# Rescheduling of the convolution, the SSD pair steps and the start-up loads, with work moved between the Pool, Activation, Vector and SP queues

A Trainium2 kernel in raw Bass for eight cores, reviewed for correctness before it was run.

## The reference

~~~python
import numpy as np
import jax
import jax.numpy as jnp
def _softmax(x, axis=-1):
    return jax.nn.softmax(x, axis=axis)
def _gelu(x):
    return jax.nn.gelu(x, approximate=True)
def _silu(x):
    return jax.nn.silu(x)
def _sigmoid(x):
    return jax.nn.sigmoid(x)
def _layernorm(x, axis=-1, eps=1e-5):
    m = jnp.mean(x, axis=axis, keepdims=True)
    v = jnp.var(x, axis=axis, keepdims=True)
    return (x - m) / jnp.sqrt(v + eps)
def _scatter_add(tgt, idx, src, axis=0):
    return tgt.at[idx].add(src)
def _segment_sum(src, seg, n):
    return jax.ops.segment_sum(src, seg, n)
kernel_name = 'mk_macaron_d1_jaxref_1024_5980af'
def setup_inputs(seed: int = 0):
    np.random.seed(seed)
    _w = jnp.asarray
    def _L0_attn_setup():
        import jax, jax.numpy as jnp
        import numpy as np
        D_MODEL, EXPAND, D_STATE, D_CONV, HEADDIM = (1024, 2, 64, 4, 64)
        D_INNER = EXPAND * D_MODEL
        NHEADS = D_INNER // HEADDIM
        CONV_DIM = D_INNER + 2 * D_STATE
        D_IN_PROJ = 2 * D_INNER + 2 * D_STATE + NHEADS
        EPS = 1e-05
        def _layernorm(x, w, b):
            mu = jnp.mean(x, axis=-1, keepdims=True)
            var = jnp.mean(jnp.square(x - mu), axis=-1, keepdims=True)
            return (x - mu) * jax.lax.rsqrt(var + EPS) * w + b
        def _mamba2(x, in_proj_w, conv_w, conv_b, dt_bias, A_log, D, norm_w, out_proj_w):
            Bt, L, _ = x.shape
            zxbcdt = x @ in_proj_w.T
            z = zxbcdt[..., :D_INNER]
            xBC = zxbcdt[..., D_INNER:D_INNER + CONV_DIM]
            dt = jax.nn.softplus(zxbcdt[..., D_INNER + CONV_DIM:] + dt_bias)
            xp = jnp.pad(xBC, ((0, 0), (D_CONV - 1, 0), (0, 0)))
            conv = conv_b
            for k in range(D_CONV):
                conv = conv + xp[:, k:k + L, :] * conv_w[:, k]
            xBC = jax.nn.silu(conv)
            xs = xBC[..., :D_INNER].reshape(Bt, L, NHEADS, HEADDIM)
            Bm = xBC[..., D_INNER:D_INNER + D_STATE]
            Cm = xBC[..., D_INNER + D_STATE:]
            A = -jnp.exp(A_log)
            def step(h, inp):
                x_t, dt_t, B_t, C_t = inp
                dA = jnp.exp(dt_t * A)
                h = h * dA[:, :, None, None] + (dt_t[:, :, None] * x_t)[..., None] * B_t[:, None, None, :]
                y = jnp.einsum('bhpn,bn->bhp', h, C_t)
                return (h, y)
            h0 = jnp.zeros((Bt, NHEADS, HEADDIM, D_STATE), x.dtype)
            xsT = jnp.moveaxis(xs, 1, 0)
            dtT = jnp.moveaxis(dt, 1, 0)
            BT = jnp.moveaxis(Bm, 1, 0)
            CT = jnp.moveaxis(Cm, 1, 0)
            _, ys = jax.lax.scan(step, h0, (xsT, dtT, BT, CT))
            y = jnp.moveaxis(ys, 0, 1) + xs * D[None, None, :, None]
            y = y.reshape(Bt, L, D_INNER)
            y = y * jax.nn.silu(z)
            y = y * jax.lax.rsqrt(jnp.mean(jnp.square(y), axis=-1, keepdims=True) + EPS) * norm_w
            return y @ out_proj_w.T
        key = jax.random.key(seed)
        ks = jax.random.split(key, 16)
        s = 0.02
        inp = {'x': jax.random.normal(ks[0], (2, 2048, D_MODEL), jnp.float32), 'ln1_w': jnp.ones((D_MODEL,), jnp.float32), 'ln1_b': jnp.zeros((D_MODEL,), jnp.float32), 'in_proj_w': jax.random.normal(ks[1], (D_IN_PROJ, D_MODEL), jnp.float32) * s, 'conv_w': jax.random.normal(ks[2], (CONV_DIM, D_CONV), jnp.float32) * 0.3, 'conv_b': jnp.zeros((CONV_DIM,), jnp.float32), 'dt_bias': jnp.log(jnp.expm1(jnp.exp(jax.random.uniform(ks[3], (NHEADS,), jnp.float32, jnp.log(0.001), jnp.log(0.1))))), 'A_log': jnp.log(jax.random.uniform(ks[4], (NHEADS,), jnp.float32, 1.0, 16.0)), 'D': jnp.ones((NHEADS,), jnp.float32), 'norm_w': jnp.ones((D_INNER,), jnp.float32), 'out_proj_w': jax.random.normal(ks[5], (D_MODEL, D_INNER), jnp.float32) * s, 'ln2_w': jnp.ones((D_MODEL,), jnp.float32), 'ln2_b': jnp.zeros((D_MODEL,), jnp.float32), 'mlp_w1': jax.random.normal(ks[6], (4 * D_MODEL, D_MODEL), jnp.float32) * s, 'mlp_b1': jnp.zeros((4 * D_MODEL,), jnp.float32), 'mlp_w2': jax.random.normal(ks[7], (D_MODEL, 4 * D_MODEL), jnp.float32) * s, 'mlp_b2': jnp.zeros((D_MODEL,), jnp.float32)}
        return inp
    _L0_attn_in = _L0_attn_setup()
    def _L0_ffn_setup():
        import jax, jax.numpy as jnp
        import numpy as np
        B, S, D_MODEL, D_FF = (4, 2048, 1024, 4096)
        def _quantum_transform(hidden, theta, w_real, w_imag):
            imag = w_imag * jnp.sin(theta + hidden * 0.1)
            quantum_phase = jnp.cos(theta) * w_real + jnp.sin(theta) * w_imag
            return hidden + quantum_phase * imag * 0.1
        key = jax.random.key(seed)
        ks = jax.random.split(key, 8)
        return {'x': jax.random.normal(ks[0], (B, S, D_MODEL), dtype=jnp.float32), 'W1': jax.random.normal(ks[1], (D_MODEL, D_FF), dtype=jnp.float32) * (1.0 / np.sqrt(D_MODEL)), 'b1': jnp.zeros((D_FF,), dtype=jnp.float32), 'quantum_phases': jax.random.normal(ks[2], (D_FF,), dtype=jnp.float32) * (2.0 * np.pi), 'quantum_weights_real': jax.random.normal(ks[3], (D_FF,), dtype=jnp.float32) * 0.1, 'quantum_weights_imag': jax.random.normal(ks[4], (D_FF,), dtype=jnp.float32) * 0.1, 'W2': jax.random.normal(ks[5], (D_FF, D_MODEL), dtype=jnp.float32) * (1.0 / np.sqrt(D_FF)), 'b2': jnp.zeros((D_MODEL,), dtype=jnp.float32)}
    _L0_ffn_in = _L0_ffn_setup()
    _d = {
        "L0_attn_x": _L0_attn_in["x"],
        "L0_attn_ln1_w": _L0_attn_in["ln1_w"],
        "L0_attn_ln1_b": _L0_attn_in["ln1_b"],
        "L0_attn_in_proj_w": _L0_attn_in["in_proj_w"],
        "L0_attn_conv_w": _L0_attn_in["conv_w"],
        "L0_attn_conv_b": _L0_attn_in["conv_b"],
        "L0_attn_dt_bias": _L0_attn_in["dt_bias"],
        "L0_attn_A_log": _L0_attn_in["A_log"],
        "L0_attn_D": _L0_attn_in["D"],
        "L0_attn_norm_w": _L0_attn_in["norm_w"],
        "L0_attn_out_proj_w": _L0_attn_in["out_proj_w"],
        "L0_attn_ln2_w": _L0_attn_in["ln2_w"],
        "L0_attn_ln2_b": _L0_attn_in["ln2_b"],
        "L0_attn_mlp_w1": _L0_attn_in["mlp_w1"],
        "L0_attn_mlp_b1": _L0_attn_in["mlp_b1"],
        "L0_attn_mlp_w2": _L0_attn_in["mlp_w2"],
        "L0_attn_mlp_b2": _L0_attn_in["mlp_b2"],
        "L0_ffn_W1": _L0_ffn_in["W1"],
        "L0_ffn_b1": _L0_ffn_in["b1"],
        "L0_ffn_quantum_phases": _L0_ffn_in["quantum_phases"],
        "L0_ffn_quantum_weights_real": _L0_ffn_in["quantum_weights_real"],
        "L0_ffn_quantum_weights_imag": _L0_ffn_in["quantum_weights_imag"],
        "L0_ffn_W2": _L0_ffn_in["W2"],
        "L0_ffn_b2": _L0_ffn_in["b2"],
    }
    _x0 = _d["L0_attn_x"]
    _d["L0_attn_x"] = jax.random.normal(jax.random.fold_in(jax.random.key(seed), 1), (16, 2048, 1024), dtype=_x0.dtype)
    del _x0
    return _d
def reference(L0_attn_x, L0_attn_ln1_w, L0_attn_ln1_b, L0_attn_in_proj_w, L0_attn_conv_w, L0_attn_conv_b, L0_attn_dt_bias, L0_attn_A_log, L0_attn_D, L0_attn_norm_w, L0_attn_out_proj_w, L0_attn_ln2_w, L0_attn_ln2_b, L0_attn_mlp_w1, L0_attn_mlp_b1, L0_attn_mlp_w2, L0_attn_mlp_b2, L0_ffn_W1, L0_ffn_b1, L0_ffn_quantum_phases, L0_ffn_quantum_weights_real, L0_ffn_quantum_weights_imag, L0_ffn_W2, L0_ffn_b2):
    def _L0_attn_ref(x, ln1_w, ln1_b, in_proj_w, conv_w, conv_b, dt_bias, A_log, D, norm_w, out_proj_w, ln2_w, ln2_b, mlp_w1, mlp_b1, mlp_w2, mlp_b2):
        import jax, jax.numpy as jnp
        import numpy as np
        D_MODEL, EXPAND, D_STATE, D_CONV, HEADDIM = (1024, 2, 64, 4, 64)
        D_INNER = EXPAND * D_MODEL
        NHEADS = D_INNER // HEADDIM
        CONV_DIM = D_INNER + 2 * D_STATE
        D_IN_PROJ = 2 * D_INNER + 2 * D_STATE + NHEADS
        EPS = 1e-05
        def _layernorm(x, w, b):
            mu = jnp.mean(x, axis=-1, keepdims=True)
            var = jnp.mean(jnp.square(x - mu), axis=-1, keepdims=True)
            return (x - mu) * jax.lax.rsqrt(var + EPS) * w + b
        def _mamba2(x, in_proj_w, conv_w, conv_b, dt_bias, A_log, D, norm_w, out_proj_w):
            Bt, L, _ = x.shape
            zxbcdt = x @ in_proj_w.T
            z = zxbcdt[..., :D_INNER]
            xBC = zxbcdt[..., D_INNER:D_INNER + CONV_DIM]
            dt = jax.nn.softplus(zxbcdt[..., D_INNER + CONV_DIM:] + dt_bias)
            xp = jnp.pad(xBC, ((0, 0), (D_CONV - 1, 0), (0, 0)))
            conv = conv_b
            for k in range(D_CONV):
                conv = conv + xp[:, k:k + L, :] * conv_w[:, k]
            xBC = jax.nn.silu(conv)
            xs = xBC[..., :D_INNER].reshape(Bt, L, NHEADS, HEADDIM)
            Bm = xBC[..., D_INNER:D_INNER + D_STATE]
            Cm = xBC[..., D_INNER + D_STATE:]
            A = -jnp.exp(A_log)
            def step(h, inp):
                x_t, dt_t, B_t, C_t = inp
                dA = jnp.exp(dt_t * A)
                h = h * dA[:, :, None, None] + (dt_t[:, :, None] * x_t)[..., None] * B_t[:, None, None, :]
                y = jnp.einsum('bhpn,bn->bhp', h, C_t)
                return (h, y)
            h0 = jnp.zeros((Bt, NHEADS, HEADDIM, D_STATE), x.dtype)
            xsT = jnp.moveaxis(xs, 1, 0)
            dtT = jnp.moveaxis(dt, 1, 0)
            BT = jnp.moveaxis(Bm, 1, 0)
            CT = jnp.moveaxis(Cm, 1, 0)
            _, ys = jax.lax.scan(step, h0, (xsT, dtT, BT, CT))
            y = jnp.moveaxis(ys, 0, 1) + xs * D[None, None, :, None]
            y = y.reshape(Bt, L, D_INNER)
            y = y * jax.nn.silu(z)
            y = y * jax.lax.rsqrt(jnp.mean(jnp.square(y), axis=-1, keepdims=True) + EPS) * norm_w
            return y @ out_proj_w.T
        res = x
        h = _layernorm(x, ln1_w, ln1_b)
        h = _mamba2(h, in_proj_w, conv_w, conv_b, dt_bias, A_log, D, norm_w, out_proj_w)
        x = res + h
        res = x
        h = _layernorm(x, ln2_w, ln2_b)
        h = jax.nn.gelu(h @ mlp_w1.T + mlp_b1, approximate=False) @ mlp_w2.T + mlp_b2
        return res + h
    def _L0_ffn_ref(x, W1, b1, quantum_phases, quantum_weights_real, quantum_weights_imag, W2, b2):
        import jax, jax.numpy as jnp
        import numpy as np
        B, S, D_MODEL, D_FF = (4, 2048, 1024, 4096)
        def _quantum_transform(hidden, theta, w_real, w_imag):
            imag = w_imag * jnp.sin(theta + hidden * 0.1)
            quantum_phase = jnp.cos(theta) * w_real + jnp.sin(theta) * w_imag
            return hidden + quantum_phase * imag * 0.1
        hidden = jnp.einsum('bsd,df->bsf', x, W1) + b1
        q = _quantum_transform(hidden, quantum_phases, quantum_weights_real, quantum_weights_imag)
        act = jax.nn.relu(q)
        return jnp.einsum('bsf,fd->bsd', act, W2) + b2
    x = L0_attn_x
    x = x + 0.5 * _L0_ffn_ref(_layernorm(x, axis=-1), L0_ffn_W1, L0_ffn_b1, L0_ffn_quantum_phases, L0_ffn_quantum_weights_real, L0_ffn_quantum_weights_imag, L0_ffn_W2, L0_ffn_b2)
    x = x + _L0_attn_ref(_layernorm(x, axis=-1), L0_attn_ln1_w, L0_attn_ln1_b, L0_attn_in_proj_w, L0_attn_conv_w, L0_attn_conv_b, L0_attn_dt_bias, L0_attn_A_log, L0_attn_D, L0_attn_norm_w, L0_attn_out_proj_w, L0_attn_ln2_w, L0_attn_ln2_b, L0_attn_mlp_w1, L0_attn_mlp_b1, L0_attn_mlp_w2, L0_attn_mlp_b2)
    x = x + 0.5 * _L0_ffn_ref(_layernorm(x, axis=-1), L0_ffn_W1, L0_ffn_b1, L0_ffn_quantum_phases, L0_ffn_quantum_weights_real, L0_ffn_quantum_weights_imag, L0_ffn_W2, L0_ffn_b2)
    return x
~~~

## The kernel before

This version passed the check below.

Parts that the change does not touch are left out, as marked.

~~~python
import math
import numpy as np
import concourse.bass as bass
import concourse.mybir as mybir
from concourse.bass_utils import run_bass_kernel_spmd
F32 = mybir.dt.float32
F16 = mybir.dt.float16
AF = mybir.ActivationFunctionType
ALU = mybir.AluOpType
D = 1024
DI = 2048
NPAIR = 16
DFF = 4096
LSEQ = 2048
T = 4096
TT = 512
NT = T // TT
EPS = 1e-5
NCORE = 8
NCH = 35
XW = 516
NSLOT = 5
KC = 32
KD = 40
MASKED = -30000.0
PI_HI = 3.140625
PI_LO = math.pi - 3.140625
RND = 12582912.0
PCOL = {}
# ... lines 30 to 35 left out
NPRM = _c
# ... lines 37 to 41 left out
class Prog:
# ... lines 43 to 47 left out
    def sem(self, name):
        return Sem(self.nc.alloc_semaphore(name), name)
    def emit(self, e, fn, after=(), sem=None, amt=1, mark=True):
        need = {}
        for tok in after:
# ... lines 53 to 66 left out
        return tok
    def dma(self, e, out, in_, after, sem):
        return self.emit(e, lambda g: g.dma_start(out=out, in_=in_), after, sem, 16)
    def finalize(self, blk):
# ... lines 71 to 102 left out
def build_program():
    nc = bass.Bass("TRN2", target_bir_lowering=False)
    dram = lambda n, sh, dt, k="Internal": nc.dram_tensor(n, sh, dt, kind=k).ap()
# ... lines 106 to 122 left out
    B = Prog(nc)
    sb = lambda n, sh, dt: nc.alloc_sbuf_tensor(n, sh, dt)
    actb = sb("actb", [128, 32 * TT], F16)
    zx = sb("zx", [128, 16 * TT + 18 * XW], F16)
    X = [sb(f"X{i}", [128, 8 * TT], F16) for i in range(4)]
    H = [sb(f"H{i}", [128, 8 * TT], F16) for i in range(2)]
    wslot = [sb(f"w{i}", [128, 2048], F16) for i in range(NSLOT)]
    L = sb("L", [128, 4096], F16)
    R = [sb(f"R{i}", [128, 512], F16) for i in range(2)]
    RE = [sb(f"RE{i}", [128, 512], F16) for i in range(2)]
# ... lines 133 to 160 left out
    pbank = [nc.alloc_psum_tensor(f"pb{i}", [128, 512], F32) for i in range(8)]
# ... lines 162 to 166 left out
    P = lambda n, c=0: prm[:, PCOL[n][0] + c:PCOL[n][0] + c + 1]
    PW = lambda n: prm[:, PCOL[n][0]:PCOL[n][0] + PCOL[n][1]]
# ... lines 169 to 186 left out
    def tr(out, in_, iden, after=(), mark=False):
        return B.emit("pe", lambda e: e.transpose(out, in_, iden), after, mark=mark)
    def act(out, in_, func, after=(), bias=0.0, scale=1.0):
        if func == AF.Copy or (func in (AF.Square, AF.Exp, AF.Silu) and isinstance(bias, float)):
            return B.emit("act", lambda e: e.activation(out, in_, func, scale=scale), after)
# ... lines 192 to 196 left out
    def tt(out, a, b, op, after=()):
        return B.emit("dve", lambda e: e.tensor_tensor(out, a, b, op), after)
    def stt(out, a, s, b, o0, o1, after=()):
        return B.emit("dve", lambda e: e.scalar_tensor_tensor(out, a, s, b, o0, o1), after)
    def cp(out, in_, after=(), eng="dve"):
        return B.emit(eng, lambda e: e.tensor_copy(out, in_), after)
    def fill(out, v, after=(), eng="dve"):
        return B.emit(eng, lambda e: e.memset(out, v), after)
    agenda = {}
    state = {"pos": 0}
    def at(pos, fn, *args):
        assert pos > state["pos"], (pos, state["pos"])
        agenda.setdefault(pos, []).append((fn, args))
# ... lines 210 to 215 left out
    y_c2 = B.sem("y_c2")
    t_prm = B.dma("sp", prm[:, :], c_prm, (), y_c)
    t_cst = B.dma("sp", iden32[:, :], c_iden[0:64, 0:64], (), y_c2)
    B.dma("pool", iden16[:, :], c_iden, (), g_c)
    t_id16 = B.dma("pool", neg[:, :], c_low, (), g_c)
    xsem = [B.sem(f"x_ld{i}") for i in range(4)]
    xfree = [()] * 4
    tok = {}
    def load_x(key, t, src, slot):
        assert xfree[slot] is not None
        tok[key] = B.dma("pool", X[slot][:, :], src, xfree[slot], xsem[slot])
        xfree[slot] = None
    ttile = lambda d, t: d[:, t * 8 * TT:(t + 1) * 8 * TT]
    stage = [actb[:, i * 8192:(i + 1) * 8192].bitcast(F32) for i in range(2)]
    xst = [B.sem(f"x_st{i}") for i in range(16)]
    t_xst = {}
    for tl in range(2):
        for c in range(8):
            t_xst[(tl, c)] = B.dma("sp", ch(stage[tl], c), ch(ttile(xin, tl), c), (), xst[tl * 8 + c])
    v_ones = fill(ones16[:, :], 1.0)
    fill(epsc, EPS)
# ... lines 237 to 241 left out
    for buf in [BT2] + dxb:
        fill(buf[:, :], 0.0)
    t = ts(pxa, PW("th"), 1.0 / math.pi, RND, ALU.mult, ALU.add, (t_prm,))
    t = ts(pxa, pxa, -RND, None, ALU.add, after=(t,))
    t = stt(pxb, pxa, -PI_HI, PW("th"), ALU.mult, ALU.add, (t,))
    t = stt(pxb, pxa, -PI_LO, pxb, ALU.mult, ALU.add, (t,))
    t_r = t
    a1 = act(pxc, pxb, AF.Sin, (t_r,), scale=0.5)
    a2 = act(pxd, pxb, AF.Sin, scale=1.0)
    a3 = act(Aneg, P("al"), AF.Exp, (t_prm, t))
    t = stt(sbias, PW("b1"), 0.1, pxb, ALU.mult, ALU.add, (t,))
    t = tt(pxa, pxc, pxc, ALU.mult, (a1,))
    t = ts(pxa, pxa, -2.0, 1.0, ALU.mult, ALU.add, (t,))
    t = tt(pxa, pxa, PW("wr"), ALU.mult, (t,))
    t2 = tt(pxc, pxd, PW("wi"), ALU.mult, (a2,))
    t = tt(pxa, pxa, pxc, ALU.add, (t2,))
    t = stt(Kc, pxa, 0.1, PW("wi"), ALU.mult, ALU.mult, (t,))
    ts(Aneg, Aneg, -1.0, None, ALU.mult, after=(a3,))
    t_prep = ts(hb2, PW("b2"), 0.5, None, ALU.mult)
    NUNIT = {"f1": 16, "f2": 16, "ip": 18, "op": 8, "m1": 16, "m2": 16}
    phases = [("F", 1, (0, 1)), ("F", 1, (2, 3)), ("F", 1, (4, 5)), ("IP", 0),
              ("F", 1, (6,)), ("F", 1, (7,))]
    for p in range(NT):
        phases.append(("OP", p))
        phases.append(("IP", p + 1) if p + 1 < NT else ("F", 2, (0,)))
        phases.append(("M", p))
    phases += [("F", 2, (1, 2)), ("F", 2, (3, 4)), ("F", 2, (5, 6)), ("F", 2, (7,))]
# ... lines 269 to 271 left out
    for phs in phases:
# ... lines 273 to 276 left out
        elif phs[0] == "M":
            ks = ("m1", "m2")
            n += 512
        elif phs[0] == "IP":
            ks = ("ip",)
            n += 280
        else:
            ks = ("op",)
            n += 128
        for k in ks:
            units += [(k, i) for i in range(NUNIT[k])]
    wsem = [B.sem(f"w_ld{i}") for i in range(NSLOT)]
    wcsem = [B.sem(f"w_cast{i}") for i in range(NSLOT)]
    wbsem = [B.sem(f"w_wb{i}") for i in range(NSLOT)]
    incache = {}
    loaded = {}
    wstate = {"next": 0, "use": 0}
    def load_unit(after):
        i = wstate["next"]
        if i >= len(units):
            return
        wstate["next"] += 1
        k, u = units[i]
        s = i % NSLOT
        cols = min(2048, wsrc[k].shape[1] - u * 2048)
        sl = wslot[s][:, 0:cols]
        part = slice(u * 2048, u * 2048 + cols)
        if (k, u) in incache:
            loaded[i] = B.dma("sp", sl, cache[k][:, part], tuple(after) + tuple(incache[(k, u)]), wsem[s])
        else:
            loaded[i] = B.dma("pool", sl, wsrc[k][:, part], after, wcsem[s])
            incache[(k, u)] = (B.dma("sp", cache[k][:, part], sl, (loaded[i],), wbsem[s]),)
    def unit(k, u):
        i = wstate["use"]
        assert units[i] == (k, u), (units[i], k, u)
        wstate["use"] += 1
        return wslot[i % NSLOT], loaded[i], i
    def unit_done(i, t_pe):
        k, u = units[i]
        after = [t_pe]
        if i < 32:
            after += list(incache[(k, u)])
        load_unit(after)
    for _ in range(NSLOT):
        load_unit(())
    for k in range(2):
        fill(RE[k][:, :], 0.0, eng="pool")
        t = fill(R[k][:, :], 0.0, eng="pool")
        B.dma("pool", R[k][KC:KD, :], c_neg, (t,), g_c)
    t = fill(L[:, :], 0.0, eng="pool")
    t_ind = B.dma("pool", L[0:KD, :], c_ind, (t,), g_c)
    csem = [B.sem(f"cast{i}") for i in range(2)]
    cast_i = [0]
    def cast_job(k, a, b):
        s = csem[cast_i[0] % 2]
        cast_i[0] += 1
        t_c = B.dma("pool", cache[k][:, a:b], wsrc[k][:, a:b], ((s, s.n),) if s.n else (), s)
        for u in range(a // 2048, (b + 2047) // 2048):
            incache[(k, u)] = incache.get((k, u), ()) + (t_c,)
# ... lines 336 to 345 left out
    def op_load(j):
        a = j * 512
        k, _, after = opst.take()
        t_l = B.dma("pool", exd[k][:, :], wsrc["op"][:, a:a + 512], after, opsem[k])
        opo[j] = (k, t_l)
    def op_scale(j):
# ... lines 352 to 355 left out
        t_v = tt(Gb[k][:, 0:512].rearrange("p (k m) -> p k m", k=4),
                 exd[k][:, :].rearrange("p (k m) -> p k m", k=4), nwb, ALU.mult,
                 (t_l, (opwb[k], opwb[k].n) if opwb[k].n else None))
        opst.put(k, t_v)
        t_w = B.dma("pool", cache["op"][:, a:a + 512], Gb[k][:, 0:512], (t_v,), opwb[k])
        u = a // 2048
        incache[("op", u)] = incache.get(("op", u), ()) + (t_w,)
# ... lines 363 to 370 left out
    hfree = [(), ()]
    def ln_stats(key, src, ready, pos, d, ring, lag):
        st = {}
        def sums(c):
# ... lines 375 to 377 left out
            ks, bs, af = st["s"]
            st["ts"] = mm(pf[bs], ones16[:, :], ch(src, c), c == 0, c == 7,
                          (af if c == 0 else ()) + (tok[ready(c)], v_ones), mark=(c == 7))
            k, buf, af = sqr.take()
            st[c] = (k, buf, act(buf[:, :], ch(src, c), AF.Square, af + (tok[ready(c)],)))
        def squares(c):
            kq, bq, af = st["q"]
# ... lines 385 to 412 left out
    lnfree = {"m": (), "r": ()}
    def ln_apply(key, src, kind, hi, pos, d, aff=None):
        st = {}
        out = H[hi]
# ... lines 417 to 445 left out
    x2sem = [B.sem(f"x2_{i}") for i in range(2)]
    def f_phase(stage, tiles):
        pend = []
        def relu(item):
# ... lines 450 to 456 left out
        for fc, ti, tl in ((4 * q + j, ti, tl) for q in range(8) for ti, tl in enumerate(tiles) for j in range(4)):
# ... lines 458 to 472 left out
                kv, vbuf, af = vtrm.take()
                t_v = stt(vbuf[:, :], sbuf[:, :], Kc[:, fc:fc + 1], pf[bk], ALU.mult, ALU.add, af + (t_s,))
                strm.put(ks, t_v)
                dense.put(kb, t_v)
# ... lines 477 to 482 left out
        for dc in range(8):
            ua = unit("f2", 2 * dc)
            ub = unit("f2", 2 * dc + 1)
            for ti, tl in enumerate(tiles):
                src = (actb[:, :], zx[:, 0:32 * TT])[ti]
                kb, bk, af = dense.take()
                for kc in range(32):
                    wb, t_w, ui = (ua, ub)[kc // 16]
                    o = (kc % 16) * 128
                    t_pe = mm(pf[bk], wb[:, o:o + 128], src[:, kc * TT:(kc + 1) * TT], kc == 0, kc == 31,
                              (af if kc == 0 else ()) + (t_w, tok[("act", ti, kc)]),
                              mark=(kc in (15, 31)))
                    tick()
                    if kc == 15 and ti == len(tiles) - 1:
                        unit_done(ui, t_pe)
                if ti == len(tiles) - 1:
                    unit_done(ub[2], t_pe)
                slot = f_x(stage, tl)
                kt, tb, af = tmpr.take()
                t_a = act(tb[:, :], pf[bk], AF.Identity, af + (t_pe, t_prep), bias=hb2[:, dc:dc + 1], scale=0.5)
                dense.put(kb, t_a)
                if stage == 1:
                    t_v = tt(ch(X[slot], dc), tb[:, :], ch(X[slot], dc), ALU.add, (t_a,))
                    tmpr.put(kt, t_v)
                    if dc == 7:
                        tok[("xd1", tl)] = B.dma("pool", ttile(xd1, tl), X[slot][:, :], (t_v,), stsem[slot])
                        xfree[slot] = (tok[("xd1", tl)],)
                else:
                    t_v = tt(tb[:, :], tb[:, :], ch(X[slot], dc), ALU.add, (t_a,))
                    o = tl * 8 * TT + dc * TT
                    t_o = B.dma("pool", xout[:, o:o + TT], tb[:, :], (t_v,), osem[kt])
                    tmpr.put(kt, t_o)
                    if dc == 7:
                        xfree[slot] = (t_v,)
        ipt["opdone"] = sdone["pe"] = (t_pe,)
    f_h = {}
    f_x = lambda stage, tl: (0, 1, 2, 3, 0, 1, 2, 1)[tl] if stage == 1 else (tl + 3) % 4
    m_x = lambda p: (p + 3) % 4
    def ln_f(stage, tl, hi, pos, apos, d=6, da=6, ring=dering):
        f_h[(stage, tl)] = hi
        slot = f_x(stage, tl)
        key = ("lnf", stage, tl)
        roots = ln_stats(key, X[slot], lambda c: ("x", stage, tl), pos, d, ring, 9)
        at(pos + 7 * d + 22, roots, False)
        ln_apply(key, X[slot], 0, hi, apos, da)
    sdone = {"pe": (), "dve": (), "act": ()}
    scsem = B.sem("scr_st")
    llsem = B.sem("scr_ld")
    ipt = {}
    def ip_phase(p):
        for g in range(NCH):
            if g % 2 == 0:
                wb, t_w, ui = unit("ip", g // 2)
            kb, bk, af = dense.take()
            for kc in range(8):
                o = (g % 2) * 1024 + kc * 128
                t_pe = mm(pf[bk], wb[:, o:o + 128], ch(H[1], kc), kc == 0, kc == 7,
                          (af + (t_w,) if kc == 0 else ()) + (tok[(("lnm", p), "h", kc)],),
                          mark=(kc == 7))
                tick()
            if g % 2 == 1 or g == NCH - 1:
                unit_done(ui, t_pe)
            if g == 0:
                t_e = ts(exd[0][0:64, :], pf[bk][0:64, :], P("dtb")[0:64, :], 80.0, ALU.add, ALU.min,
                         (t_pe,) + sdone["act"])
                ipt["dtr"] = t_e
            elif g < 19:
                c = 15 + g if g in (1, 2) else g - 3
                t_e = act(xdat(c), pf[bk], AF.Copy, (t_pe,) + sdone["dve"])
                ipt[("raw", c)] = t_e
            else:
                t_e = act(zc(g - 19), pf[bk], AF.Silu, (t_pe,) + ipt["opdone"])
                ipt[("z", g - 19)] = t_e
            dense.put(kb, t_e)
        hfree[1] = (t_pe,)
    def conv_pair(ca, cb, pos):
        st = {}
        def taps0():
            for c in (ca, cb):
                k, buf, af = cvr.take()
                t_a = B.emit("pool", lambda e, o=buf[:, :], i=xrow(c, 1, 513), k=P("cw", c * 4): e.tensor_scalar(
                    o, i, k, None, ALU.mult), af + (ipt["tail"], ipt[("raw", c)], t_prm))
                st[c] = (k, buf, t_a)
                ipt[("tailout", c)] = cp(sbar[:, c * 4:c * 4 + 3], xrow(c, 513, 516), (ipt[("raw", c)], ipt["tail"]), "pool")
        def taps():
            for j in range(1, 4):
                for c in (ca, cb):
                    k, buf, t_1 = st[c]
                    st[c] = (k, buf, stt(buf[:, :], xrow(c, 1 + j, 513 + j), P("cw", c * 4 + j), buf[:, :],
                                         ALU.mult, ALU.add, (t_1,)))
        def out():
            for c in (ca, cb):
                k, buf, t_1 = st[c]
                t_a = act(xdat(c), buf[:, :], AF.Silu, (t_1, ipt[("tailout", c)]), bias=P("cb", c))
                cvr.put(k, t_a)
                ipt[("xs", c)] = t_a
        at(pos, taps0)
        at(pos + 8, taps)
        at(pos + 32, out)
    def ip_side(p):
        i0 = start[("IP", p)]
        def begin():
            if p % 4 == 0:
                ipt["tail"] = fill(xs_all[:, :, 1:4], 0.0, sdone["pe"] + sdone["dve"])
                if p > 0:
                    t_c = fill(carry[:, :], 0.0, sdone["pe"] + tuple(tok[("carry", i)] for i in range(NPAIR)))
                    for i in range(NPAIR):
                        tok[("carry", i)] = t_c
            else:
                ipt["tail"] = cp(xs_all[:, :, 1:4], sbar[:, :].rearrange("p (c t) -> p c t", c=18)[:, :, 0:3],
                                 sdone["pe"] + sdone["dve"] + (ipt[("tailout", 15)],))
        at(i0 + 1, begin)
        conv_pair(16, 17, i0 + 36)
        for j in range(8):
            conv_pair(2 * j, 2 * j + 1, i0 + 80 + 26 * j)
        dtv, wv, cum = exd[0], exd[1], exd[2]
        hi16 = Gb[0][0:64, 0:512]
        def softplus():
            t_a = act(dtv[0:64, :], dtv[0:64, :], AF.Exp, (ipt["dtr"],))
            ipt["dt"] = act(dtv[0:64, :], dtv[0:64, :], AF.Ln, (t_a,), bias=onec[0:64, :])
        def scans():
            t_a = ts(wv[0:64, :], dtv[0:64, :], Aneg[0:64, :], None, ALU.mult, after=(ipt["dt"],))
            for c in range(4):
                s = slice(c * 128, (c + 1) * 128)
                t_s = B.emit("dve", lambda e, s=s: e.tensor_tensor_scan(
                    cum[0:64, s], wv[0:64, s], zeroc[0:64, :].to_broadcast([64, 128]), 0.0, ALU.add, ALU.add), (t_a,))
            t_h = cp(hi16, cum[0:64, :], (t_s, incache[("op", 7)][-1], incache[("op", 7)][-2]) + sdone["pe"])
            c3 = cum[0:64, :].rearrange("p (c t) -> p c t", c=4)
            ipt["cq"] = tt(wv[0:64, :].rearrange("p (c t) -> p c t", c=4),
                           c3[:, :, 127:128].to_broadcast([64, 4, 128]), c3, ALU.subtract, (t_s,))
            for k in range(2):
                rows = slice(32 * k, 32 * k + 32)
                t_k = stt(R[k][0:32, :], hi16[rows, :], P("nlo")[rows, :], cum[rows, :], ALU.mult, ALU.add,
                          (t_h, t_ind) + sdone["pe"])
                ipt["R"] = cp(RE[k][0:32, :], R[k][0:32, :], (t_k,))
                t_st = B.dma("pool", scr[rows, :], R[k][0:32, :], (ipt["R"],), scsem)
            src = scr.rearrange("(k m h) (c s) -> m c k h s", k=2, m=2, c=4)
            for m in range(2):
                dst = L[KC + 4 * m:KC + 4 * m + 4, :].rearrange("c (k h s) -> c k h s", k=2, h=16)
                for k in range(2):
                    ipt["L"] = B.dma("pool", dst[:, k], src[m, :, k], (t_st, t_ind) + sdone["pe"], llsem)
        def decay():
            ipt["cqe"] = act(wv[0:64, :], wv[0:64, :], AF.Exp, (ipt["cq"],), scale=P("lo")[0:64, :])
        def weights():
            ipt["w"] = tt(wv[0:64, :], wv[0:64, :], dtv[0:64, :], ALU.mult, (ipt["cqe"], ipt["dt"]))
        def turn():
            k, bk, af = tuy.take()
            for c in range(4):
                t_p = tr(pf[bk][:, c * 64:(c + 1) * 64], wv[0:64, c * 128:(c + 1) * 128], iden32[0:64, 0:64],
                         af + (ipt["w"], t_cst), mark=(c == 3))
            ipt["tok"] = cp(tok_dt[:, :], pf[bk][:, 0:256], (t_p,) + sdone["dve"])
            tuy.put(k, ipt["tok"])
        def scores():
            k, bk, af = tuy.take()
            for c in range(4):
                o = c * 128
                t_p = mm(pf[bk][:, o:o + 128], xrow(16, 4 + o, 132 + o), xrow(17, 4 + o, 132 + o),
                         True, True, af + (ipt[("xs", 16)], ipt[("xs", 17)]), mark=(c == 3))
            t_v = ts(Sm[:, :], pf[bk], 0.5, None, ALU.mult, after=(t_p,))
            tuy.put(k, t_v)
            ipt["Sm"] = t_v
            k, bk, af = tuy.take()
            for c in range(4):
                o = c * 128
                t_p = tr(ph[bk][:, o:o + 128], xrow(16, 4 + o, 132 + o), iden16[:, :], af + (t_id16,), mark=(c == 3))
            t_v = cp(BT2[:, :].rearrange("p (c x) -> p c x", c=4)[:, :, 0:64],
                     ph[bk][:, 0:512].rearrange("p (c x) -> p c x", c=4)[:, :, 0:64], (t_p,) + sdone["pe"])
            t_v = cp(BT2[:, :].rearrange("p (c x) -> p c x", c=4)[:, :, 128:192],
                     ph[bk][:, 0:512].rearrange("p (c x) -> p c x", c=4)[:, :, 64:128], (t_p,) + sdone["pe"])
            tuy.put(k, t_v)
            ipt["BT2"] = t_v
        at(i0 + 11, softplus)
        at(i0 + 22, scans)
        at(i0 + 60, decay)
        at(i0 + 72, weights)
        at(i0 + 95, turn)
        at(i0 + 108, scores)
    exr = Ring(exd)
    Gr = Ring(Gb)
    Er = Ring(Eb)
    dxr = Ring(dxb)
    dxwr = Ring(dxwb)
    hcr = Ring(hcb)
    ytr = Ring(ytb)
    def padded(buf):
        v = buf[:, :].rearrange("p (c x) -> p c x", c=4)
        return v.rearrange("p c (h f) -> p c h f", f=64)[:, :, 0:3:2, :]
    def ssd_side(p, base, S):
        ps = [dict() for _ in range(NPAIR)]
        def turn_x(i):
            s = ps[i]
            k, bk, af = tuy.take()
            for c in range(4):
                t_p = tr(ph[bk][:, c * 128:(c + 1) * 128], xrow(i, 4 + c * 128, 132 + c * 128), iden16[:, :],
                         af + (ipt[("xs", i)],), mark=(c == 3))
            pt = ph[bk][:, 0:512].rearrange("p (c h f) -> p c h f", c=4, h=2)
            t3 = tok_dt[:, :].rearrange("p (c h) -> p c h", c=4)
            kd, dx, afd = dxr.take()
            kw, dxw, afw = dxwr.take()
            for (o, buf, afx, nm) in ((0, padded(dx), afd, "dx"),
                                      (16, dxw[:, :].rearrange("p (c h f) -> p c h f", c=4, h=2), afw, "dxw")):
# ... lines 684 to 689 left out
        def decays(i):
            s = ps[i]
            s["ex"] = []
            for j in range(2):
# ... lines 694 to 697 left out
                t_p = mm(pf[bk], L[:, h * 128:(h + 1) * 128], R[i // 8][:, :], False, True,
                         (ipt["L"], ipt["R"], t_ind), mark=True)
                ke, ex, afe = exr.take()
                t_a = act(ex[:, :], pf[bk], AF.Exp, (t_p,) + afe)
                dering.put(k, t_a)
                s["ex"].append((ke, ex, t_a))
        def decay_in(i):
# ... lines 705 to 711 left out
            s["E"] = (ke, eb, t_a)
        def gates(i):
            s = ps[i]
            kg, gb, afg = Gr.take()
            for j in range(2):
                ke, ex, t_a = s["ex"][j]
                s["G"] = stt(gb[:, j * 512:(j + 1) * 512], ex[:, :], 1.0, Sm[:, :], ALU.min, ALU.mult,
                             (t_a, ipt["Sm"]) + afg)
                exr.put(ke, s["G"])
            s["Gb"] = (kg, gb)
            ke, eb, t_a = s["E"]
            s["C"] = tt(eb[:, :], eb[:, :], xdat(17), ALU.mult, (t_a, ipt[("xs", 17)]))
        def update(i):
            s = ps[i]
            k, bk, af = tuy.take()
# ... lines 727 to 736 left out
            for c in range(4):
                t_h = stt(s["H"][c + 1], s["H"][c], dAb[:, 4 * i + c:4 * i + c + 1], pf[bk][:, c * 128:(c + 1) * 128],
                          ALU.mult, ALU.add, (t_p, s["dA"], t_h) + afh)
                if c == 2:
                    s["h3"] = t_h
            s["h4"] = t_h
            tuy.put(k, t_h)
            s["hc"] = kh
        def outputs(i):
            s = ps[i]
            k, bk, af = tuy.take()
# ... lines 748 to 759 left out
            dxr.put(kd, t_p)
            tok[("carry", i)] = cp(s["H"][0], s["H"][4], (t_p, s["h4"]), "pool")
            hcr.put(s["hc"], tok[("carry", i)])
            ky, yb, _ = ytr.take()
            t_y = stt(yb[:, :], xdat(i), P("Dp", i), pf[bk], ALU.mult, ALU.add, (t_p,))
            tuy.put(k, t_y)
            s["y"] = (ky, yb, t_y)
        def gate(i):
            s = ps[i]
            ky, yb, t_y = s["y"]
            t_g = tt(zc(i), yb[:, :], zc(i), ALU.mult, (t_y, ipt[("z", i)]))
            ytr.put(ky)
            tok[("g", i)] = t_g
            if i == NPAIR - 1:
                sdone["dve"] = (t_g,)
                sdone["pe"] = ((B.own["pe"], B.own["pe"].n),)
                sdone["act"] = ((B.own["act"], B.own["act"].n), t_g)
        for i in range(NPAIR + 1):
            b = base + i * S
            if i < NPAIR:
                at(b, turn_x, i)
                at(b + 1, decays, i)
                at(b + 2, decay_in, i)
            if i > 0:
                at(b + 10, outputs, i - 1)
            if i < NPAIR:
                at(b + 17, gates, i)
            if i > 0:
                at(b + 14, gate, i - 1)
            if i < NPAIR:
                at(b + 19, update, i)
        return base + NPAIR * S + 13
    def rms_side(base, S, pos):
        st = {}
        def square(i):
            if i == 0:
                st["b"] = dense.take()
            k, buf, af = sqr.take()
            st[i] = (k, buf, act(buf[:, :], zc(i), AF.Square, af + (tok[("g", i)],)))
        def total(i):
            k, buf, t_a = st[i]
            kb, bk, af = st["b"]
            t_p = mm(pf[bk], ones16[:, :], buf[:, :], i == 0, i == NPAIR - 1, (af if i == 0 else ()) + (t_a,), mark=True)
            sqr.put(k, t_p)
            st["t"] = t_p
        q = pos
        for i in range(NPAIR):
            q = max(q + 8, base + (i + 1) * S + 17)
            at(q, square, i)
            at(q + 11, total, i)
        def root():
            kb, bk, _ = st["b"]
            t_a = act(rms[:, :], pf[bk], AF.Ln, (st["t"], t_prep), bias=epsc, scale=1.0 / DI)
            dense.put(kb, t_a)
            tok["rms"] = act(rms[:, :], rms[:, :], AF.Exp, (t_a,), scale=-0.5)
        at(q + 14, root)
        return q + 15
    def op_phase(p):
        slot = m_x(p)
        for dc in range(8):
            wb, t_w, ui = unit("op", dc)
            kb, bk, af = dense.take()
            for kc in range(16):
                t_pe = mm(pf[bk], wb[:, kc * 128:(kc + 1) * 128], zc(kc), kc == 0, kc == 15,
                          (af + (t_w,) if kc == 0 else ()) + (tok[("g", kc)],), mark=(kc == 15))
                tick()
            unit_done(ui, t_pe)
            kt, tb, af = tmpr.take()
            t_1 = tt(tb[:, :], pf[bk], rms[:, :], ALU.mult, (t_pe, tok["rms"]) + af)
            dense.put(kb, t_1)
            t_2 = tt(ch(X[slot], dc), tb[:, :], ch(X[slot], dc), ALU.add, (t_1, tok[(("lnm", p), "u", dc)]))
            tmpr.put(kt, t_2)
            tok[("v", p, dc)] = t_2
        ipt["opdone"] = (t_pe,)
    xrsem = [B.sem(f"xr{i}") for i in range(2)]
    def m_phase(p):
        slot = m_x(p)
        for fc in range(32):
# ... lines 838 to 840 left out
            for kc in range(8):
                o = (fc % 2) * 1024 + kc * 128
                t_pe = mm(pf[bk], wb[:, o:o + 128], ch(H[0], kc), kc == 0, kc == 7,
                          (af + (t_w,) if kc == 0 else ()) + (tok[(("ln2", p), "h", kc)],), mark=(kc == 7))
                tick()
            if fc % 2 == 1:
                unit_done(ui, t_pe)
            t_a = act(ch(actb, fc), pf[bk], AF.Gelu, (t_pe,), bias=P("mb1", fc))
            dense.put(kb, t_a)
            tok[("act", 0, fc)] = t_a
        hfree[0] = (t_pe,)
        xq = {}
        def fetch(dc):
            k, buf, af = xrr.take()
            o = p * 8 * TT + dc * TT
            xq[dc] = (k, buf, B.dma("pool", buf[:, :], xd1[:, o:o + TT], af + (tok[("xd1", p)],), xrsem[k]))
        fetch(0)
        for dc in range(8):
# ... lines 859 to 861 left out
            for kc in range(32):
                wb, t_w, ui = (ua, ub)[kc // 16]
                t_pe = mm(pf[bk], wb[:, (kc % 16) * 128:(kc % 16) * 128 + 128], ch(actb, kc), kc == 0, kc == 31,
                          (af if kc == 0 else ()) + (t_w, tok[("act", 0, kc)]), mark=(kc in (15, 31)))
                tick()
                if kc in (15, 31):
# ... lines 868 to 870 left out
            kt, tb, af = tmpr.take()
            t_1 = stt(tb[:, :], pf[bk], P("mb2", dc), ch(X[slot], dc), ALU.add, ALU.add,
                      (t_pe, tok[("v", p, dc)]) + af)
            dense.put(kb, t_1)
            k, buf, t_x = xq[dc]
            t_2 = tt(buf[:, :], tb[:, :], buf[:, :], ALU.add, (t_1, t_x))
            tmpr.put(kt, t_2)
            o = p * 8 * TT + dc * TT
            t_s = B.dma("pool", xd2[:, o:o + TT], buf[:, :], (t_2,), x2sem[k])
            xrr.put(k, t_s)
            tok[("xd2", p)] = tok.get(("xd2", p), ()) + (t_s,)
        xfree[slot] = (t_1,)
    def x1_again(p):
        xfree_s = m_x(p)
        assert xfree[xfree_s] is not None
        tok[("x1", p)] = B.dma("pool", X[xfree_s][:, :], ttile(xd1, p), xfree[xfree_s] + (tok[("xd1", p)],), xsem[xfree_s])
        xfree[xfree_s] = None
    def x2_load(tl):
        s = f_x(2, tl)
        assert xfree[s] is not None
        tok[("x", 2, tl)] = B.dma("pool", X[s][:, :], ttile(xd2, tl), xfree[s] + tok[("xd2", tl)], xsem[s])
        xfree[s] = None
    def ln_m(p, pos, rpos, apos, d=5, da=9):
        key = ("lnm", p)
        roots = ln_stats(key, X[m_x(p)], lambda c: ("x1", p), pos, d, dering, 9)
        at(rpos, roots, True)
        ln_apply(key, X[m_x(p)], 1, 1, apos, da, "ln1")
    lp = start[("F", 1, (0, 1))]
    f_h[(1, 0)], f_h[(1, 1)] = 0, 1
    for tl in (0, 1):
        for c in range(8):
            tok[("x0", tl, c)] = act(ch(X[tl], c), ch(stage[tl], c), AF.Copy, (t_xst[(tl, c)],))
        xfree[tl] = None
        key = ("lnf", 1, tl)
        roots = ln_stats(key, X[tl], lambda c, tl=tl: ("x0", tl, c), 1, 2, dering, 3)
        at(30, roots, False)
        ln_apply(key, X[tl], 0, tl, 31, 1)
        for q in range(60):
            for fn, args in agenda.pop(q, ()):
                fn(*args)
    for nxt, prev, hs in (((2, 3), (0, 1), (0, 1)), ((4, 5), (2, 3), (0, 1))):
        b = start[("F", 1, prev)]
        for j, tl in enumerate(nxt):
            at(b + 200 + 100 * j, load_x, ("x", 1, tl), tl, ttile(xin, tl), tl % 4)
            ln_f(1, tl, hs[j], b + 530 + 150 * j, b + 620 + 150 * j)
    b = start[("F", 1, (4, 5))]
    at(b + 150, x1_again, 0)
    at(b + 250, load_x, ("x", 1, 6), 6, ttile(xin, 6), 2)
    ln_m(0, b + 525, b + 590, b + 600, da=8)
    ln_f(1, 6, 0, b + 700, b + 790)
    b = start[("IP", 0)]
    at(b + 10, load_x, ("x", 1, 7), 7, ttile(xin, 7), 1)
    b = start[("F", 1, (6,))]
    ln_f(1, 7, 0, b + 300, b + 390, da=9, ring=dense)
    b = start[("F", 1, (7,))]
    at(b + 10, x1_again, 1)
    ln_m(1, b + 440, b + 500, start[("OP", 0)] + 3)
    for p in range(NT):
        ip_side(p)
        mlike = ("F", 1, (7,)) if p == 0 else ("M", p - 1)
        b = start[mlike]
        if p == 0:
            base, S = start[("F", 1, (6,))] + 6, 56
        else:
            base, S = b + 6, 27
        ssd_side(p, base, S)
        q = rms_side(base, S, b + 262)
        o = start[("OP", p)]
        if 0 < p < NT - 1:
            at(start[("M", p - 2)] + 20 if p > 1 else start[("OP", 0)] + 5, x1_again, p + 1)
            ln_m(p + 1, start[("IP", p)] + 170, b + 425, b + 438, d=6)
        elif p == NT - 1:
            f_h[(2, 0)] = 1
            at(start[("M", p - 2)] + 20, x2_load, 0)
            roots = ln_stats(("lnf", 2, 0), X[f_x(2, 0)], lambda c: ("x", 2, 0), start[("IP", p)] + 170, 6, dering, 9)
            at(b + 425, roots, False)
            ln_apply(("lnf", 2, 0), X[f_x(2, 0)], 0, 1, b + 438, 9)
        nx = o + 128
        key = ("ln2", p)
        st8 = ln_stats(key, X[m_x(p)], lambda c, p=p: ("v", p, c), o + 26, 16, dering, 9)
        at(nx + 34, st8, False)
        ln_apply(key, X[m_x(p)], 2, 0, nx + 66, 11, "ln2")
    b = start[("M", 7)]
    at(b + 5, x2_load, 1)
    at(b + 10, x2_load, 2)
    ln_f(2, 1, 1, b + 60, b + 130, da=9)
    ln_f(2, 2, 0, b + 300, b + 380, da=9)
    for nxt, prev in (((3, 4), (1, 2)), ((5, 6), (3, 4))):
        b = start[("F", 2, prev)]
        for j, tl in enumerate(nxt):
# ... lines 961 to 965 left out
    for phs in phases:
        assert state["pos"] == start[phs], (phs, state["pos"], start[phs])
        if phs[0] == "F":
            f_phase(phs[1], phs[2])
        elif phs[0] == "IP":
            ip_phase(phs[1])
        elif phs[0] == "OP":
            op_phase(phs[1])
        else:
            m_phase(phs[1])
    assert not agenda, len(agenda)
    B.emit("pool", None, [(s, s.n) for s in osem], mark=False)
    with nc.Block() as blk:
        B.finalize(blk)
# ... lines 980 to 986 left out
def make_inputs(I):
# ... lines 988 to 992 left out
    dup = lambda a: np.concatenate([a[0:2048], a[2048:2112], a[2048:2112], a[2112:2176], a[2112:2176]], 0)
    cw = dup(f("L0_attn_conv_w"))
    cb = dup(f("L0_attn_conv_b"))
    prm = np.zeros((128, NPRM), np.float32)
    def put(n, a):
        o, wd = PCOL[n]
        prm[:, o:o + wd] = a
    for n, src, k in [("ln1w", "L0_attn_ln1_w", 8), ("ln1b", "L0_attn_ln1_b", 8), ("ln2w", "L0_attn_ln2_w", 8),
                      ("ln2b", "L0_attn_ln2_b", 8), ("b1", "L0_ffn_b1", 32), ("b2", "L0_ffn_b2", 8),
                      ("th", "L0_ffn_quantum_phases", 32), ("wr", "L0_ffn_quantum_weights_real", 32),
                      ("wi", "L0_ffn_quantum_weights_imag", 32), ("mb1", "L0_attn_mlp_b1", 32),
                      ("mb2", "L0_attn_mlp_b2", 8), ("nw", "L0_attn_norm_w", 16)]:
        put(n, fm_vec(I[src], k))
    put("cw", cw.reshape(18, 128, 4).transpose(1, 0, 2).reshape(128, 72))
    put("cb", cb.reshape(18, 128).T)
    put("Dp", np.repeat(f("L0_attn_D").reshape(16, 2).T, 64, axis=0))
    twice = lambda v: np.tile(np.concatenate([v[0:16], v[0:16], v[16:32], v[16:32]], 0), (2, 1))
# ... lines 1010 to 1047 left out
~~~

## The change

The change relieves the Pool engine and spreads the side work of the mamba layer more evenly under the dense matmuls. The first convolution tap becomes a scaled copy on the Activation engine. Chunks 10 to 15 are convolved one at a time inside the SSD window instead of at the end of the input projection, and the decay scratch store and reload go through the SP queue. SSD steps are reordered so that outputs, gating and the state update come earlier. At start-up the first x tile gets DMA priority over weight units 1 to 4, and it is converted on the Vector engine.

~~~diff
--- before.py
+++ after.py
@@ -297,8 +297,10 @@
             return
         wstate["next"] += 1
         k, u = units[i]
         s = i % NSLOT
+        if 0 < i < NSLOT:
+            after = (t_xst[(0, 7)],)
         cols = min(2048, wsrc[k].shape[1] - u * 2048)
         sl = wslot[s][:, 0:cols]
         part = slice(u * 2048, u * 2048 + cols)
         if (k, u) in incache:
@@ -554,33 +556,32 @@
                 t_e = act(zc(g - 19), pf[bk], AF.Silu, (t_pe,) + ipt["opdone"])
                 ipt[("z", g - 19)] = t_e
             dense.put(kb, t_e)
         hfree[1] = (t_pe,)
-    def conv_pair(ca, cb, pos):
+    def conv(chunks, pos, taps, out):
         st = {}
-        def taps0():
-            for c in (ca, cb):
+        def tap0():
+            for c in chunks:
                 k, buf, af = cvr.take()
-                t_a = B.emit("pool", lambda e, o=buf[:, :], i=xrow(c, 1, 513), k=P("cw", c * 4): e.tensor_scalar(
-                    o, i, k, None, ALU.mult), af + (ipt["tail"], ipt[("raw", c)], t_prm))
+                t_a = act(buf[:, :], xrow(c, 1, 513), AF.Copy, af + (ipt["tail"], ipt[("raw", c)]), scale=P("cw", c * 4))
                 st[c] = (k, buf, t_a)
                 ipt[("tailout", c)] = cp(sbar[:, c * 4:c * 4 + 3], xrow(c, 513, 516), (ipt[("raw", c)], ipt["tail"]), "pool")
-        def taps():
-            for j in range(1, 4):
-                for c in (ca, cb):
-                    k, buf, t_1 = st[c]
-                    st[c] = (k, buf, stt(buf[:, :], xrow(c, 1 + j, 513 + j), P("cw", c * 4 + j), buf[:, :],
-                                         ALU.mult, ALU.add, (t_1,)))
-        def out():
-            for c in (ca, cb):
+        def tap(j):
+            for c in chunks:
+                k, buf, t_1 = st[c]
+                st[c] = (k, buf, stt(buf[:, :], xrow(c, 1 + j, 513 + j), P("cw", c * 4 + j), buf[:, :],
+                                     ALU.mult, ALU.add, (t_1,)))
+        def silu():
+            for c in chunks:
                 k, buf, t_1 = st[c]
                 t_a = act(xdat(c), buf[:, :], AF.Silu, (t_1, ipt[("tailout", c)]), bias=P("cb", c))
                 cvr.put(k, t_a)
                 ipt[("xs", c)] = t_a
-        at(pos, taps0)
-        at(pos + 8, taps)
-        at(pos + 32, out)
-    def ip_side(p):
+        at(pos, tap0)
+        for j in range(3):
+            at(taps[j], tap, j + 1)
+        at(out, silu)
+    def ip_side(p, base, S):
         i0 = start[("IP", p)]
         def begin():
             if p % 4 == 0:
                 ipt["tail"] = fill(xs_all[:, :, 1:4], 0.0, sdone["pe"] + sdone["dve"])
@@ -591,11 +592,15 @@
             else:
                 ipt["tail"] = cp(xs_all[:, :, 1:4], sbar[:, :].rearrange("p (c t) -> p c t", c=18)[:, :, 0:3],
                                  sdone["pe"] + sdone["dve"] + (ipt[("tailout", 15)],))
         at(i0 + 1, begin)
-        conv_pair(16, 17, i0 + 36)
-        for j in range(8):
-            conv_pair(2 * j, 2 * j + 1, i0 + 80 + 26 * j)
+        conv((16, 17), i0 + 29, (i0 + 48,) * 3, i0 + 70)
+        for j in range(5):
+            q = i0 + 80 + 28 * j
+            conv((2 * j, 2 * j + 1), q, (q + 6,) * 3, q + 30)
+        for c in range(10, 16):
+            q = base + (c - 9) * S
+            conv((c,), q + 3, (q + 6, q + 16, q + S - 2), q + S + 3)
         dtv, wv, cum = exd[0], exd[1], exd[2]
         hi16 = Gb[0][0:64, 0:512]
         def softplus():
             t_a = act(dtv[0:64, :], dtv[0:64, :], AF.Exp, (ipt["dtr"],))
@@ -614,14 +619,14 @@
                 rows = slice(32 * k, 32 * k + 32)
                 t_k = stt(R[k][0:32, :], hi16[rows, :], P("nlo")[rows, :], cum[rows, :], ALU.mult, ALU.add,
                           (t_h, t_ind) + sdone["pe"])
                 ipt["R"] = cp(RE[k][0:32, :], R[k][0:32, :], (t_k,))
-                t_st = B.dma("pool", scr[rows, :], R[k][0:32, :], (ipt["R"],), scsem)
+                t_st = B.dma("sp", scr[rows, :], R[k][0:32, :], (ipt["R"],), scsem)
             src = scr.rearrange("(k m h) (c s) -> m c k h s", k=2, m=2, c=4)
             for m in range(2):
                 dst = L[KC + 4 * m:KC + 4 * m + 4, :].rearrange("c (k h s) -> c k h s", k=2, h=16)
                 for k in range(2):
-                    ipt["L"] = B.dma("pool", dst[:, k], src[m, :, k], (t_st, t_ind) + sdone["pe"], llsem)
+                    ipt["L"] = B.dma("sp", dst[:, k], src[m, :, k], (t_st, t_ind) + sdone["pe"], llsem)
         def decay():
             ipt["cqe"] = act(wv[0:64, :], wv[0:64, :], AF.Exp, (ipt["cq"],), scale=P("lo")[0:64, :])
         def weights():
             ipt["w"] = tt(wv[0:64, :], wv[0:64, :], dtv[0:64, :], ALU.mult, (ipt["cqe"], ipt["dt"]))
@@ -654,10 +659,10 @@
         at(i0 + 11, softplus)
         at(i0 + 22, scans)
         at(i0 + 60, decay)
         at(i0 + 72, weights)
-        at(i0 + 95, turn)
-        at(i0 + 108, scores)
+        at(i0 + 92, turn)
+        at(i0 + 102, scores)
     exr = Ring(exd)
     Gr = Ring(Gb)
     Er = Ring(Eb)
     dxr = Ring(dxb)
@@ -780,15 +785,13 @@
                 at(b, turn_x, i)
                 at(b + 1, decays, i)
                 at(b + 2, decay_in, i)
             if i > 0:
-                at(b + 10, outputs, i - 1)
+                at(b + 8, outputs, i - 1)
+                at(b + 10, gate, i - 1)
             if i < NPAIR:
-                at(b + 17, gates, i)
-            if i > 0:
-                at(b + 14, gate, i - 1)
-            if i < NPAIR:
-                at(b + 19, update, i)
+                at(b + 15, update, i)
+                at(b + 22, gates, i)
         return base + NPAIR * S + 13
     def rms_side(base, S, pos):
         st = {}
         def square(i):
@@ -898,9 +901,12 @@
     lp = start[("F", 1, (0, 1))]
     f_h[(1, 0)], f_h[(1, 1)] = 0, 1
     for tl in (0, 1):
         for c in range(8):
-            tok[("x0", tl, c)] = act(ch(X[tl], c), ch(stage[tl], c), AF.Copy, (t_xst[(tl, c)],))
+            if tl == 0:
+                tok[("x0", tl, c)] = cp(ch(X[tl], c), ch(stage[tl], c), (t_xst[(tl, c)],))
+            else:
+                tok[("x0", tl, c)] = act(ch(X[tl], c), ch(stage[tl], c), AF.Copy, (t_xst[(tl, c)],))
         xfree[tl] = None
         key = ("lnf", 1, tl)
         roots = ln_stats(key, X[tl], lambda c, tl=tl: ("x0", tl, c), 1, 2, dering, 3)
         at(30, roots, False)
@@ -925,15 +931,14 @@
     b = start[("F", 1, (7,))]
     at(b + 10, x1_again, 1)
     ln_m(1, b + 440, b + 500, start[("OP", 0)] + 3)
     for p in range(NT):
-        ip_side(p)
-        mlike = ("F", 1, (7,)) if p == 0 else ("M", p - 1)
-        b = start[mlike]
+        b = start[("F", 1, (7,)) if p == 0 else ("M", p - 1)]
         if p == 0:
             base, S = start[("F", 1, (6,))] + 6, 56
         else:
             base, S = b + 6, 27
+        ip_side(p, base, S)
         ssd_side(p, base, S)
         q = rms_side(base, S, b + 262)
         o = start[("OP", p)]
         if 0 < p < NT - 1:
~~~

## The check

The check is the build for the chip, then a run in the instruction-level simulator with its race detector on. The run must end, and the outputs must be finite and agree with the reference within bounds. The ways it can end:

A. it passes
B. a data race: two accesses to the same memory (SBUF, PSUM or DRAM) that nothing orders, a PSUM bank conflict among them
C. a semaphore race: a wait that different increments can meet, or an increment or clear that is not ordered with a wait and can change what the wait sees
D. deadlock or hang: instructions wait on each other for ever, whether the build finds the cycle, the simulator stops, or the run times out
E. NaN or inf turns up in an output or on the way
F. wrong values: finite, but they differ from the reference by more than the check allows
G. a read of memory that was never written or still holds another tile's data, or an access out of bounds
H. the build refuses the kernel: no space, an operand or instruction that the hardware rules do not allow, or a check of the builder such as low-precision accumulation
I. the chip stops the program with an error

## The review, before the run

**Program order and waits.** Every wait is on a token that an earlier `emit` returned, and each engine stream is in emission order. Moving work cannot close a wait cycle. What can break includes a Python key read too early, a ring taken while empty, and an ordering that Pool's program order used to supply.

**Convolution positions.**
- Raw chunks 16 and 17 are emitted by `i0+24`, and `tap0` runs at `i0+29`. Silu at `i0+70` precedes `scores` at `i0+102`.
- For pairs 0 to 4, raw chunk c is emitted after tick `8(c+4)`, so chunk 9 is ready at 104. Its `tap0` is at 192 and its silu at 222, inside the 280-tick phase.
- For single chunk c, silu is at `base+(c-8)*S+3` and `turn_x(c)` at `base+c*S`. That leaves nearly eight strides, both for S=27 and for S=56.
- Three taps at one position run in insertion order 1, 2, 3.

**Ring `cvr`.** The old pairs overlapped (next take at +26, put at +32), so four buffers were already needed. The new pairs overlap the same way (+28 against +30). For singles, silu(c) and `tap0`(c+1) share a position, but silu was registered first, so its put comes first.

**First tap on Activation.**
- It waits on `ipt["tail"]` (Vector) and `ipt[("raw", c)]`.
- `t_prm` is dropped, but this engine already waited for it in `a3 = act(Aneg, P("al"), AF.Exp, (t_prm, t))`.
- The next trip's `begin` overwrites columns 1:4 on Vector. Tap 1 on Vector waited for the Activation tap, so Vector order closes that write-after-read.
- Silu still waits on `ipt[("tailout", c)]` before it overwrites the row.
- Chunk 15 is still the last Pool tail copy, so `begin`'s wait on `("tailout", 15)` covers `sbar`.
- xs lies in `zx`, which only two-tile F phases reuse. F(6), F(7) and M use `actb`.

**SSD reorder.** For pair i the order is update at +15, gates at +22, outputs at S+8, gate at S+10.
- `update` reads `dAb`, dxw and the carry. Everything visible in `gates` sets only G, Gb and C, which `outputs` consumes later.
- `tuy` keeps its order: turn_x, outputs, update. `Gr` is put at +8 before the take at +22. `exr` is put at +22 before the next takes at S+1.
- `sdone` is recorded at `base+16S+10`, after gates(15) and outputs(15), so it still covers exd, L and R.
- RMS squares start no earlier than `base+(i+1)*S+17`, after gate(i). The last one lands at M+455.

**Scratch on SP.**
- Both stores count on `scsem`, and the loads wait for the second token, which is the full total. The four loads on `llsem` are waited for in total by PE.
- The next scr and R writes follow `sdone["pe"]`, and PE had waited for `ipt["L"]`, so reuse is ordered.
- `t_ind` covers the Pool fills explicitly, so losing Pool's order costs nothing.
- The Trainium skill, "DMA: Bandwidth & Descriptors", allows a casting DMA only from GpSimd. R and L are F16, but the declaration of `scr` is not shown. An F32 `scr` would be refused at build. F16 fits a buffer holding R's fp16 rows.

**Start-up.**
- Units 1 to 4 wait for `t_xst[(0, 7)]`, an SP load with no dependency on weights.
- Vector now reads `stage[0]`, which aliases `actb`. Each relu item into `actb` carries a `t_v` from Vector emitted after those copies, so the overwrite is ordered if relu waits on it, as its place in the pipeline implies.
- Activation squares and the PE sums wait on `tok[("x0", 0, c)]`.

**Numerics and operands.** The tap is the same product, fp32 inside and rounded to the same buffer. `AF.Copy` with a [128,1] fp32 scale takes the branch with no bias pointer. The Trainium skill, "ScalarE: Activation LUTs", lists per-partition pointers for scale and Copy-type work on this engine.

**Least trust.** The `scr` dtype behind the move to SP comes first. Next is whether `cvr`'s buffers, declared in lines not shown, alias anything F or M uses now that taps run there. The old last pair already ran 14 ticks into the following phase, which argues against unsynchronised aliasing.

Chances: A 0.86, B 0.05, C 0.01, D 0.01, E 0.01, F 0.02, G 0.01, H 0.03, I 0.00.
Forecast: A

## The result

The version passed the check. It also gave the right result on a Trainium2 chip.

## Which parts matter

Each of these was run through the same check:

- the change without its part at lines 301 to 301 (from `cols = min(2048, wsrc[k].shape[1] - u * 2048)`) of the kernel before: passed the check
- the change without its part at lines 623 to 659 (from `ipt["L"] = B.dma("pool", dst[:, k], src[m, :, k], (t_st, t_ind) + sdon`) of the kernel before: passed the check

## Why

The version passed the check and gave the right result on the chip. Two runs with a part left out also passed. They show that those two parts were not needed for correctness. The ordering arguments below come from the printed code.

**Start-up gate.** `if 0 < i < NSLOT:` replaces `after` only for units 1 to 4. Those are loaded by `for _ in range(NSLOT): load_unit(())`, so nothing but an empty tuple is lost. The new token, `t_xst[(0, 7)]`, belongs to an SP load with no waits, emitted before any weight write-back on SP. Pool's wait therefore cannot close a cycle. The run without this part passed, so the gate only sets priority. Had the test been `i > 0`, later loads would have lost the `t_pe` from `unit_done`, and a DMA could have overwritten a slot PE was still reading (not run).

**Vector copy of the first tile.** `stage[0]` is the first 8192 columns of `actb`, which the F phase later fills. Each matmul of the sums waits for `(tok[ready(c)], v_ones)`, over all eight chunks. The normalised tile depends on those sums, and every F1 result of that tile depends on the normalised tile. The Vector reads are therefore finished before any activation of that tile can replace the staged data.

**First tap on Activation.** The tap waits for `ipt["tail"]` and `ipt[("raw", c)]`. It drops `t_prm`, but `a3` already waited for that token on the same engine. Silu overwrites the row only after the last tap and `ipt[("tailout", c)]`. The next `begin` rewrites columns 1:4 on Vector, and tap 1 on Vector had already waited for the Activation tap.

**Conv positions.** Silu of chunk c, from 10 to 15, runs at `base+(c-8)*S+3`, and `turn_x(c)` at `base+c*S`. The gap is 8S-3: 213 ticks for S=27 and 445 for S=56. Silu(c) and `tap0`(c+1) share a position, but `conv` registers silu(c) first, so the buffer is put back before the next take. Chunk 15 still makes the last tail copy, so `begin`'s wait on `("tailout", 15)` still covers all of `sbar`.

**SSD order.** For S=27, gates at +22 return the `exd` buffers before the next pair's decays at S+1=28. They also precede that pair's own outputs at S+8=35. Gate comes at S+10=37, and RMS squares start no earlier than S+17. `sdone` is recorded in gate(15), after gates(15) and outputs(15).

**Scratch through SP.** Both stores increment `scsem`, and the loads wait for the second store's token, which is the full total. PE waits for the last `llsem` token, the total of all four loads. The next writes of R follow `sdone["pe"]`, taken after PE used R and L. Waiting for the first store's token alone would have let the k=1 loads read rows still in flight (not run). The run without the part that starts at the load line and ends at the `turn` and `scores` positions passed. In the printed code the store line lies before that range.

The evidence does not settle the bodies left out (`Ring`, `emit`, `finalize`, and parts of `update` and `outputs`) or the declaration of `scr`. No run isolates the conv, SSD or Vector-copy edits, and none shows speed.

## On a chip

For this version the chip question is answered by the reported run, which gave the right result on a Trainium2 chip. The cases behind that run are not shown, nor is any timing, so whether the moves save time stays open. The Trainium skill, "DMA: Bandwidth & Descriptors", says that increments of several DMAs in flight can fill a smaller wait early; the moved scratch DMAs are safe on this point because their `scsem` and `llsem` waits are for the full totals and the next trip's DMAs on them follow `sdone["pe"]`.

## The review in hindsight

The forecast was right. What decided it was closing each move separately: the dropped `t_prm` by `a3`, the row overwrite by `ipt[("tailout", c)]`, the shared conv position by registration order, and the SP move by full-total waits and `sdone["pe"]`. The numbers hold when recounted, including M+455 for the last RMS square and the 14 ticks by which the old last pair ran into the next phase.

One argument was weaker than the code allows. For the overwrite of `stage[0]` the review leaned on relu: "so the overwrite is ordered if relu waits on it". The relu body is left out above, but the printed line with `(tok[ready(c)], v_ones)` already orders every F1 result of that tile after all eight copies.

At the start-up gate it said that the SP load has no dependency on weights. It did not add that this load also stands before the write-backs in SP's stream; its opening rule, that every wait is on a token of an earlier `emit`, already excludes a cycle there.

The `scr` dtype was a fair place for least trust. The build and both runs raised no objection, though the declaration remains unprinted.

## What to carry to other kernels

When work moves to another engine, list what the old engine's program order gave for free, and find for each item a token, or an earlier wait in the new engine's own stream, that replaces it; program order alone does not order a DMA after an earlier DMA's write on the same queue, nor a Vector read right after a write. When positions on a tick agenda move, recount every take against its put and every producer against its consumer, for each stride in use, and settle ties by registration order. When a line replaces a wait list, check which calls reach it and what they would have waited for. When several DMAs share one semaphore, check each wait against the total of every DMA that can be in flight on it, those issued later included.
